# Finer attention hand-offs: half-tile sums, shared window loads, and rebalanced Pool, Vector and Scalar work in the fused two-layer convolution

A Trainium2 kernel in raw Bass, reviewed for correctness before it was run.

## The reference

~~~python
import numpy as np
import jax
import jax.numpy as jnp
def _softmax(x, axis=-1):
    return jax.nn.softmax(x, axis=axis)
def _gelu(x):
    return jax.nn.gelu(x, approximate=True)
def _silu(x):
    return jax.nn.silu(x)
def _sigmoid(x):
    return jax.nn.sigmoid(x)
def _layernorm(x, axis=-1, eps=1e-05):
    m = jnp.mean(x, axis=axis, keepdims=True)
    v = jnp.var(x, axis=axis, keepdims=True)
    return (x - m) / jnp.sqrt(v + eps)
def _scatter_add(tgt, idx, src, axis=0):
    return tgt.at[idx].add(src)
def _segment_sum(src, seg, n):
    return jax.ops.segment_sum(src, seg, n)
kernel_name = 'mk_conv_seq_d2_conv_nchw32_r4_3a845d'
def setup_inputs(seed: int=0):
    np.random.seed(seed)
    _w = jnp.asarray
    def _rec_inputs():
        import jax
        import jax.numpy as jnp
        _gk = jax.random.key(seed)
        x = 7.22e-05 + 1 * jax.random.normal(jax.random.fold_in(_gk, 1), (16, 32, 32, 32), jnp.float32)
        return x
    x = _rec_inputs()
    def _L0_conv_setup():
        import jax, jax.numpy as jnp
        import numpy as np
        B, C, H, W = (16, 32, 32, 32)
        K = 8
        HP, WP = (H // K, W // K)
        P = HP * WP
        key = jax.random.key(seed)
        k1, k2 = jax.random.split(key)
        x = jax.random.normal(k1, (B, C, H, W), dtype=jnp.float32)
        g_weight = jax.random.normal(k2, (C * P, C * P), dtype=jnp.float32) * (1.0 / np.sqrt(C * P))
        return {'x': x, 'g_weight': g_weight}
    _L0_conv_all = _L0_conv_setup()
    _L0_conv_in = {k: v for k, v in _L0_conv_all.items() if k in ('g_weight',)}
    del _L0_conv_all
    def _L1_conv_setup():
        import jax, jax.numpy as jnp
        import numpy as np
        from jax import lax
        SHIFTS = (1, 3)
        DN = ('NCHW', 'OIHW', 'NCHW')
        def _diff_kernels(C):
            w1 = np.array([[[-1, 0, 0], [0, 1, 0], [0, 0, 0]], [[0, -1, 0], [0, 1, 0], [0, 0, 0]], [[0, 0, -1], [0, 1, 0], [0, 0, 0]], [[0, 0, 0], [-1, 1, 0], [0, 0, 0]]], dtype=np.float32)
            w1 = w1.reshape(4, 1, 3, 3)
            w2 = w1[:, :, ::-1, ::-1].copy()
            k1 = jnp.asarray(np.tile(w1, (C, 1, 1, 1)))
            k2 = jnp.asarray(np.tile(w2, (C, 1, 1, 1)))
            return (k1, k2)
        def _dwconv(x, w, dilation, groups):
            return lax.conv_general_dilated(x, w, window_strides=(1, 1), padding='SAME', rhs_dilation=(dilation, dilation), feature_group_count=groups, dimension_numbers=DN)
        def _spatial_attention(cen):
            B, C, H, W = cen.shape
            k1, k2 = _diff_kernels(C)
            outs = []
            for shift in SHIFTS:
                o1 = _dwconv(cen, k1, shift, C)
                o2 = _dwconv(cen, k2, shift, C)
                prod = (o1 * o2).reshape(B, C, 4, H, W)
                outs.append(jnp.min(prod, axis=2))
            out = jnp.stack(outs, axis=-1)
            return jnp.max(out, axis=-1) + jnp.mean(out, axis=-1)
        key = jax.random.key(seed)
        k1, k2, k3 = jax.random.split(key, 3)
        B, C, H, W = (8, 32, 64, 64)
        cen = jax.random.normal(k1, (B, C, H, W), dtype=jnp.float32)
        mask = jnp.ones((B, 1, H, W), dtype=jnp.float32)
        dw_weight = jax.random.normal(k2, (C, 1, 3, 3), dtype=jnp.float32) * 0.1
        pw_weight = jax.random.normal(k3, (C, C, 1, 1), dtype=jnp.float32) * 0.1
        return {'cen': cen, 'mask': mask, 'dw_weight': dw_weight, 'pw_weight': pw_weight}
    _L1_conv_all = _L1_conv_setup()
    _L1_conv_in = {k: v for k, v in _L1_conv_all.items() if k in ('mask', 'dw_weight', 'pw_weight')}
    del _L1_conv_all
    return {'x': x, 'L0_conv_g_weight': _L0_conv_in['g_weight'], 'L1_conv_mask': _L1_conv_in['mask'], 'L1_conv_dw_weight': _L1_conv_in['dw_weight'], 'L1_conv_pw_weight': _L1_conv_in['pw_weight']}
def reference(x, L0_conv_g_weight, L1_conv_mask, L1_conv_dw_weight, L1_conv_pw_weight):
    import jax
    import jax.numpy as jnp
    def _L0_conv_ref(x, g_weight):
        import jax, jax.numpy as jnp
        import numpy as np
        B, C, H, W = (16, 32, 32, 32)
        K = 8
        HP, WP = (H // K, W // K)
        P = HP * WP
        n, c, Hh, Ww = x.shape
        k = K
        hp, wp = (Hh // k, Ww // k)
        p = hp * wp
        residual = x
        xp = x.reshape(n, c, hp, k, wp, k).transpose(0, 1, 2, 4, 3, 5)
        xf = xp.reshape(n, c * p, k, k)
        out = jnp.einsum('oi,nikj->nokj', g_weight, xf)
        out = out.reshape(n, c, hp, wp, k, k).transpose(0, 1, 2, 4, 3, 5).reshape(n, c, Hh, Ww)
        return out + residual
    def _L1_conv_ref(cen, mask, dw_weight, pw_weight):
        import jax, jax.numpy as jnp
        import numpy as np
        from jax import lax
        SHIFTS = (1, 3)
        DN = ('NCHW', 'OIHW', 'NCHW')
        def _diff_kernels(C):
            w1 = np.array([[[-1, 0, 0], [0, 1, 0], [0, 0, 0]], [[0, -1, 0], [0, 1, 0], [0, 0, 0]], [[0, 0, -1], [0, 1, 0], [0, 0, 0]], [[0, 0, 0], [-1, 1, 0], [0, 0, 0]]], dtype=np.float32)
            w1 = w1.reshape(4, 1, 3, 3)
            w2 = w1[:, :, ::-1, ::-1].copy()
            k1 = jnp.asarray(np.tile(w1, (C, 1, 1, 1)))
            k2 = jnp.asarray(np.tile(w2, (C, 1, 1, 1)))
            return (k1, k2)
        def _dwconv(x, w, dilation, groups):
            return lax.conv_general_dilated(x, w, window_strides=(1, 1), padding='SAME', rhs_dilation=(dilation, dilation), feature_group_count=groups, dimension_numbers=DN)
        def _spatial_attention(cen):
            B, C, H, W = cen.shape
            k1, k2 = _diff_kernels(C)
            outs = []
            for shift in SHIFTS:
                o1 = _dwconv(cen, k1, shift, C)
                o2 = _dwconv(cen, k2, shift, C)
                prod = (o1 * o2).reshape(B, C, 4, H, W)
                outs.append(jnp.min(prod, axis=2))
            out = jnp.stack(outs, axis=-1)
            return jnp.max(out, axis=-1) + jnp.mean(out, axis=-1)
        C = cen.shape[1]
        out = lax.stop_gradient(_spatial_attention(cen))
        g = _dwconv(out, dw_weight, 1, C)
        g = lax.conv_general_dilated(g, pw_weight, (1, 1), 'SAME', dimension_numbers=DN)
        out_mask = jax.nn.sigmoid(g)
        return cen * out_mask + cen
    def _gn(v, G=16, eps=1e-05):
        B_, C_, H_, W_ = v.shape
        g = v.reshape(B_, G, C_ // G, H_, W_)
        m = jnp.mean(g, axis=(2, 3, 4), keepdims=True)
        s = jnp.var(g, axis=(2, 3, 4), keepdims=True)
        return ((g - m) / jnp.sqrt(s + eps)).reshape(v.shape)
    def _ln_c(v, eps=1e-06):
        m = jnp.mean(v, axis=1, keepdims=True)
        s = jnp.var(v, axis=1, keepdims=True)
        return (v - m) / jnp.sqrt(s + eps)
    def _ln_t(v, eps=1e-05):
        m = jnp.mean(v, axis=-1, keepdims=True)
        s = jnp.var(v, axis=-1, keepdims=True)
        return (v - m) / jnp.sqrt(s + eps)
    def _to_tokens(v):
        B_, C_, H_, W_ = v.shape
        return v.reshape(B_, C_, H_ * W_).transpose(0, 2, 1)
    def _from_tokens(t, like):
        B_, C_, H_, W_ = like.shape
        return t.transpose(0, 2, 1).reshape(B_, C_, H_, W_)
    x = _L0_conv_ref(x, L0_conv_g_weight)
    x = _L1_conv_ref(x, L1_conv_mask, L1_conv_dw_weight, L1_conv_pw_weight)
    return x
_drawn_inputs = setup_inputs
def setup_inputs(seed=0):
    import zlib
    import numpy as np
    out = dict(_drawn_inputs(seed))
    spreads = {}
    factors = {}
    for name, (base, spread) in spreads.items():
        noise = np.random.default_rng([zlib.crc32(name.encode()), seed]).standard_normal(out[name].shape)
        drawn = base * np.exp(spread * noise) if base else spread * noise
        out[name] = jnp.asarray(drawn.astype(out[name].dtype))
    for name, factor in factors.items():
        out[name] = (out[name] * factor).astype(out[name].dtype)
    return out
~~~

## The kernel before

This version passed the check below.

~~~python
import concourse.bass as bass
from concourse import mybir
from contextlib import ExitStack
def build(nc, first, x, g_weight, taps, out):
    f32 = mybir.dt.float32
    ALU = mybir.AluOpType
    ACT = mybir.ActivationFunctionType
    N, C, H, W = 16, 32, 32, 32
    QUADS = 4
    P = QUADS * C
    G = N // QUADS
    HALF = G // 2
    K = 8
    HP, WP = H // K, W // K
    BANK = 512
    PAD = 3
    CW = W + 2 * PAD
    AW = W + 2
    TAPS = 3
    SHIFTS = (1, 3)
    DIRS = ((1, 1), (1, 0), (1, -1), (0, 1))
    ND = len(DIRS)
    PLANES = [(s * dy, s * dx) for s in SHIFTS for dy, dx in DIRS]
    NP = len(PLANES)
    SLOT_BANKS = 6
    SUM_BANK = 2
    SMALL = (0, 1, 2, 3, 4, 5, 0, 1)
    SMALL_NEXT = (2, 3, 4, 5, 0, 1, 2, 3)
    WIDE = (0, 2, 4, 0, 2, 2, 0, 4)
    WIDE_AFTER_SUM = (0, 0, 2, 4, 0, 2, 0, 4)
    SMALL_AFTER_SUM = (0, 1, 0, 1, 2, 3, 4, 5)
    SLOT_BANK = (SMALL, SMALL_NEXT, WIDE, WIDE_AFTER_SUM, WIDE_AFTER_SUM, SMALL_AFTER_SUM)
    S_ROWS = [(max(0, K * h - PAD), min(H, K * (h + 1) - PAD)) for h in [0] + list(range(HP + 1))]
    T = len(S_ROWS)
    S_IMGS = [(0, G // 2), (G // 2, G)] + [(0, G)] * (T - 2)
    PIECES = [(h, g0, g1, w) for h in range(HP) for g0, g1 in (S_IMGS[:2] if h == 0 else [(0, G)])
              for w in range(0, WP, 2)]
    CEN_FOR = [min(len(PIECES), 2 * (t + 1)) for t in range(T)]
    SR = BANK // (G * W)
    LAST = H // SR - 1
    V_ROWS = [(SR * s, SR * (s + 1)) for s in range(LAST)] + [(SR * LAST, H - SR // 2), (H - SR // 2, H)]
    STRIPS = len(V_ROWS)
    AFTER = [min(t for t in range(T) if S_IMGS[t][1] == G and S_ROWS[t][1] >= min(H, r1 + 1)) for _, r1 in V_ROWS]
    UNITS = [(0,), (1, 2), (3, 4), (5,), (6,), (7,), (8,)]
    UNIT_OF = [i for i, strips in enumerate(UNITS) for _ in strips]
    STAGE_OF = [0, 1, 2, 0, 3, 4, 5]
    N_STAGES = 3
    DVE_SUBTRACTS = [(0, 0), (0, 1), (0, 4)]
    PE_SUBTRACTS = [(3, 5), (4, 5)]
    MOVE_AFTER = {(0, 1): 2, (0, 3): 3, (1, 1): 4, (1, 3): 5, (1, 7): 6, (2, 0): 7, (2, 2): 8, (2, 4): 9}
    DIFFERENCE_AFTER = {(2, 6): 0, (2, 7): 1}
    GATE_AFTER = {(3, 5): 0, (4, 2): 1, (4, 7): 2}
    POOL_UNITS = 3
    RESULT_AFTER = [(3, NP - 1), (4, 4), (5, 2)]
    PE_SUMS = range(2, T - 1)
    SUM_BEFORE_STRIP = {0: 2, 3: 3, 5: 4}
    STORE_AFTER = {2: 0, 4: 1, 6: 2}
    N_WINDOWS = 3
    WARM_BEFORE_X = 2
    WARM_BEFORE_SUM = {}
    WARM_BEFORE_STRIP = {3: 1, 5: 2}
    with ExitStack() as ctx:
        def sb(name, shape):
            return ctx.enter_context(nc.sbuf_tensor(name, shape, f32))
        def sem(name):
            return ctx.enter_context(nc.semaphore(name))
        IN_WINDOW = QUADS * SR * G * AW
        stage_at = max(N_WINDOWS * IN_WINDOW, N * K * W + WP * HP * WP * C)
        early = sb("early", [P, stage_at + (N_STAGES - 1) * G * K * W])
        W_BAND = WP * WP * C
        X_HALF = QUADS * WP * HALF * K * K
        CHUNK = WP * C + QUADS * HALF * K * K
        x_at = WP * CHUNK
        w_at = x_at + X_HALF
        chunk = [early[:, k * CHUNK:(k + 1) * CHUNK] for k in range(WP)]
        chunk_w = [c[:, 0:WP * C].rearrange("p (m c) -> p m c", m=WP) for c in chunk]
        chunk_x = [c[:, WP * C:CHUNK].rearrange("p (q f) -> p q f", q=QUADS) for c in chunk]
        x_rest = early[:, x_at:w_at].rearrange("p (w q f) -> p w q f", q=QUADS, w=WP)
        w_rest = early[:, w_at:w_at + (HP - 1) * W_BAND].rearrange("p (h m k c) -> p h m k c", h=HP - 1, m=WP, k=WP)
        w_rest_diag = early[:, w_at:w_at + (HP - 1) * W_BAND].rearrange("p (h f) -> p h f", h=HP - 1)
        window = [early[:, i * IN_WINDOW:(i + 1) * IN_WINDOW].rearrange("p (q f) -> p q f", q=QUADS)
                  for i in range(N_WINDOWS)]
        stage_places = [stage_at, 2 * IN_WINDOW, stage_at + G * K * W]
        stage = [early[:, at:at + G * K * W] for at in stage_places]
        stage += [early[:, i * BANK:(i + 1) * BANK] for i in range(max(STAGE_OF) + 1 - N_STAGES)]
        cen = sb("cen", [P, H + 2 * PAD, G, CW])
        att = sb("att", [P, H + 2, G, AW])
        u = [sb(f"u{j}", [P, (H if dy else K) + dy, G, W + abs(dx)]) for j, (dy, dx) in enumerate(PLANES)]
        m1 = [sb(f"m1_{i}", [P, G * K * W]) for i in range(2)]
        m3 = sb("m3", [P, G * K * W])
        eye = sb("eye", [P, (2 * WP - 1) * P])
        minus = sb("minus", [P, P])
        warm_sigmoid = sb("warm_sigmoid", [P, 1])
        own = sb("own", [P, HP, C])
        taps_sb = sb("taps_sb", [P, 2, TAPS + C])
        wc = sb("wc", [P, 2, TAPS, C])
        slots = ctx.enter_context(nc.psum_tensor("slots", [P, SLOT_BANKS * BANK], f32))
        acc = ctx.enter_context(nc.psum_tensor("acc", [P, 2 * BANK], f32))
        chunk_loaded = [sem(f"chunk_loaded_{k}") for k in range(WP)]
        x_loaded = sem("x_loaded")
        w_loaded = sem("w_loaded")
        taps_loaded = sem("taps_loaded")
        window_loaded = [sem("window_loaded_0"), sem("window_loaded_1")]
        last_window_dve = sem("last_window_dve")
        last_window_act = sem("last_window_act")
        part_copied = sem("part_copied")
        windows_padded = sem("windows_padded")
        stored = [sem(f"stored_{i}") for i in range(len(stage))]
        eye_zeroed = sem("eye_zeroed")
        eye_ready = sem("eye_ready")
        cen_padded = sem("cen_padded")
        att_padded = sem("att_padded")
        own_zeroed = sem("own_zeroed")
        own_ready = sem("own_ready")
        minus_zeroed = sem("minus_zeroed")
        minus_ready = sem("minus_ready")
        chunk_ready = sem("chunk_ready")
        w_ready = sem("w_ready")
        subtracted = sem("subtracted")
        u_moved = sem("u_moved")
        wc_ready = sem("wc_ready")
        mixed = sem("mixed")
        cen_ready = sem("cen_ready")
        u_ready = sem("u_ready")
        u_ready_dve = sem("u_ready_dve")
        u_copied = sem("u_copied")
        multiplied = sem("multiplied")
        compared = sem("compared")
        summed = sem("summed")
        least = sem("least")
        m3_kept = sem("m3_kept")
        weighed = sem("weighed")
        att_ready = sem("att_ready")
        convolved = sem("convolved")
        sigmoid_ready = sem("sigmoid_ready")
        gate_ready = sem("gate_ready")
        gated_pool = sem("gated_pool")
        gated = sem("gated")
        def pixels(t):
            return (S_IMGS[t][1] - S_IMGS[t][0]) * (S_ROWS[t][1] - S_ROWS[t][0]) * W
        def u_new(j, t):
            dy = PLANES[j][0]
            r0, r1 = S_ROWS[t]
            return (r0 + (dy if r0 else 0), r1 + dy)
        def u_rows(j, r0, r1, col, t):
            base = 0 if PLANES[j][0] else S_ROWS[t][0]
            return u[j][:, r0 - base:r1 - base, slice(*S_IMGS[t]), col:col + W]
        def subtract(eng, j, t):
            dy, dx = PLANES[j]
            r0, r1 = u_new(j, t)
            g = slice(*S_IMGS[t])
            left, wide = PAD + min(0, dx), W + abs(dx)
            base = 0 if dy else S_ROWS[t][0]
            return eng.tensor_tensor(
                u[j][:, r0 - base:r1 - base, g],
                cen[:, PAD + r0:PAD + r1, g, left:left + wide],
                cen[:, PAD + r0 - dy:PAD + r1 - dy, g, left - dx:left - dx + wide], ALU.subtract)
        def here(j, t):
            return u_rows(j, *S_ROWS[t], max(0, -PLANES[j][1]), t)
        def ahead(j, t):
            dy, dx = PLANES[j]
            r0, r1 = S_ROWS[t]
            return u_rows(j, r0 + dy, r1 + dy, max(0, dx), t)
        def packed(ap, t):
            return ap[:, 0:pixels(t)].rearrange("p (y g x) -> p y g x", g=S_IMGS[t][1] - S_IMGS[t][0], x=W)
        def slot(j, t):
            at = SLOT_BANK[t][j] * BANK
            return slots[:, at:at + pixels(t)]
        def slot_px(j, t):
            return packed(slot(j, t), t)
        def n_compared(j, t):
            return NP * t - 2 * t + (ND - 1) * (j // ND) + j % ND
        def banks_of(j, t):
            return range(SLOT_BANK[t][j], SLOT_BANK[t][j] - (-pixels(t) // BANK))
        def wait_freed(eng, j, t):
            if j == "sum":
                eng.wait_ge(att_ready, t + 1)
            elif j == NP - 1 and t in PE_SUMS:
                eng.wait_ge(least, t - PE_SUMS[0] + 1)
            elif j == NP - 1:
                eng.wait_ge(att_ready, t + 1)
            elif j % ND == 0:
                eng.wait_ge(multiplied, NP * t + j + 1)
            else:
                eng.wait_ge(compared, n_compared(j, t))
        def wait_slot(eng, j, t):
            held = {}
            for t0 in range(max(0, t - 1), t + 1):
                for j0 in range(NP if t0 < t else j):
                    for bank in banks_of(j0, t0):
                        held[bank] = (j0, t0)
                if t0 < t and t0 in PE_SUMS:
                    held[SUM_BANK] = held[SUM_BANK + 1] = ("sum", t0)
            for j0, t0 in dict.fromkeys(held[bank] for bank in banks_of(j, t) if bank in held):
                wait_freed(eng, j0, t0)
        def x_images(k, q, g0):
            if g0:
                return x_rest[:, k, q]
            at = chunk_x[k][:, q]
            return bass.AP(tensor=at.tensor, offset=at.offset,
                           ap=[list(at.ap[0]), [x_rest[:, k, q].offset - at.offset, G // HALF], [1, HALF * K * K]])
        def first_mixed(w):
            n = HALF * K * K
            return acc[:, w * BANK:w * BANK + n] if w < 2 else slots[:, (w + 2) * BANK:(w + 2) * BANK + n]
        def mixed_px(g0, g1, w):
            if g1 == HALF:
                return first_mixed(w).rearrange("p (g y x) -> p g y x", g=HALF, x=K)
            at = w * G * K * K
            return acc[:, at + g0 * K * K:at + g1 * K * K].rearrange("p (g y x) -> p g y x", g=g1 - g0, x=K)
        def cen_px(h, g0, g1, w):
            return cen[:, PAD + K * h:PAD + K * (h + 1), g0:g1, PAD + K * w:PAD + K * (w + 1)].rearrange(
                "p y g x -> p g y x")
        def att_px(t):
            r0, r1 = S_ROWS[t]
            return att[:, 1 + r0:1 + r1, slice(*S_IMGS[t]), 1:1 + W]
        def conv_bank(s):
            n = G * (V_ROWS[s][1] - V_ROWS[s][0]) * W
            if s >= LAST:
                return slots[:, BANK * (s - LAST):BANK * (s - LAST) + n]
            return acc[:, (s + 1) % 2 * BANK:((s + 1) % 2 + 1) * BANK]
        def unit_conv(i):
            return acc[:] if len(UNITS[i]) == 2 else conv_bank(UNITS[i][0])
        def unit_px(ap):
            return ap.rearrange("p (y g x) -> p y g x", g=G, x=W)
        def unit_rows(i):
            return V_ROWS[UNITS[i][0]][0], V_ROWS[UNITS[i][-1]][1]
        def staged(i):
            r0, r1 = unit_rows(i)
            return unit_px(stage[STAGE_OF[i]][:, 0:G * (r1 - r0) * W])
        def cen_rows(i):
            r0, r1 = unit_rows(i)
            return cen[:, PAD + r0:PAD + r1, :, PAD:PAD + W]
        def result(eng, i):
            eng.wait_ge(gate_ready, i + 1)
            return eng.tensor_tensor(staged(i), staged(i), cen_rows(i), ALU.mult)
        PARTS = QUADS * TAPS
        DVE_LAST, ACT_LAST, POOL_LAST = range(0, 6), range(6, 10), range(10, PARTS)
        def last_part(n, early_rows=False):
            q, dy = divmod(n, TAPS)
            first = SR * LAST + dy
            y0, y1 = max(0, S_ROWS[T - 1][0] + 1 - first), min(SR, H + 1 - first)
            return [(window[2][C * dy:C * (dy + 1), q, G * AW * a:G * AW * b],
                     att[C * q:C * (q + 1), first + a:first + b].rearrange("p y g x -> p (y g x)"))
                    for a, b in ([(0, y0), (y1, SR)] if early_rows else [(y0, y1)]) if b > a]
        EARLY_PARTS = sum(len(last_part(n, early_rows=True)) for n in range(PARTS))
        def window_source(s, q):
            first = att[C * q:C * (q + 1), SR * s:SR * (s + 1)].rearrange("p y g x -> p (y g x)")
            return bass.AP(tensor=first.tensor, offset=first.offset,
                           ap=[list(first.ap[0]), [G * AW, TAPS], list(first.ap[1])])
        block = ctx.enter_context(nc.Block())
        @block.sync
        def _(sp):
            for k in (0, 2):
                sp.dma_start(chunk[k], first[:, k * CHUNK:(k + 1) * CHUNK]).then_inc(chunk_loaded[k], 16)
            sp.dma_start(taps_sb[:].rearrange("p a f -> p (a f)"), taps[:, :]).then_inc(taps_loaded, 16)
            sp.wait_ge(chunk_loaded[0], 16)
            sp.dma_start(early[:, x_at:w_at], x[:, :]).then_inc(x_loaded, 16)
            sp.dma_start(early[:, w_at:w_at + (HP - 1) * W_BAND], g_weight[:, :]).then_inc(w_loaded, 16)
            def store(i):
                r0, r1 = unit_rows(i)
                if i < POOL_UNITS:
                    sp.wait_ge(gated_pool, i + 1)
                else:
                    sp.wait_ge(gated, i - POOL_UNITS + 1)
                sp.dma_start(out[:, G * r0 * W:G * r1 * W],
                             stage[STAGE_OF[i]][:, 0:G * (r1 - r0) * W]).then_inc(stored[STAGE_OF[i]], 16)
            sp.wait_ge(att_padded, 1)
            sp.wait_ge(mixed, len(PIECES))
            n = N_WINDOWS * IN_WINDOW
            r = -(-n // ((WP - 1) * P))
            sp.dma_start(early[TAPS * C:P, 0:n].rearrange("p (r f) -> p r f", r=r),
                         eye[TAPS * C:P, 0:n // r].rearrange("p (r f) -> p r f", r=1).to_broadcast(
                             [P - TAPS * C, r, n // r])).then_inc(windows_padded, 16)
            for s in range(LAST):
                sp.wait_ge(att_ready, AFTER[s] + 1)
                if s >= 2:
                    sp.wait_ge(convolved, s - 1)
                for q in range(QUADS):
                    sp.dma_start(window[s % 2][0:TAPS * C, q], window_source(s, q)
                                 ).then_inc(window_loaded[s % 2], 16)
                if s in STORE_AFTER:
                    store(STORE_AFTER[s])
            for i in range(len(STORE_AFTER), len(UNITS)):
                store(i)
            for k in range(len(stage)):
                sp.wait_ge(stored[k], 16 * STAGE_OF.count(k))
        @block.gpsimd
        def _(pool):
            nc.gpsimd.memset(eye[:], 0.0).then_inc(eye_zeroed, 1)
            pool.wait_ge(eye_zeroed, 1)
            mid = eye[:, (WP - 1) * P:WP * P]
            nc.gpsimd.affine_select(out=mid, in_=mid, compare_op=ALU.not_equal, fill=1.0, base=0,
                                    pattern=[[-1, P]], channel_multiplier=1).then_inc(eye_ready, 1)
            nc.gpsimd.memset(own[:], 0.0).then_inc(own_zeroed, 1)
            pool.wait_ge(own_zeroed, 1)
            nc.gpsimd.affine_select(out=own[:], in_=own[:], compare_op=ALU.not_equal, fill=1.0, base=0,
                                    pattern=[[-1, HP], [-HP, C]], channel_multiplier=1).then_inc(own_ready, 1)
            nc.gpsimd.memset(minus[:], 0.0).then_inc(minus_zeroed, 1)
            pool.wait_ge(minus_zeroed, 1)
            nc.gpsimd.affine_select(out=minus[:], in_=minus[:], compare_op=ALU.not_equal, fill=-1.0, base=0,
                                    pattern=[[-1, P]], channel_multiplier=1).then_inc(minus_ready, 1)
            for edge in (att[:, 0], att[:, H + 1], att[:, 1:H + 1, :, 0], att[:, 1:H + 1, :, W + 1]):
                last = nc.gpsimd.memset(edge, 0.0)
            last.then_inc(att_padded, 1)
            pool.wait_ge(cen_padded, 1)
            for t in range(T):
                pool.wait_ge(cen_ready, CEN_FOR[t])
                if t == 0:
                    pool.wait_ge(u_ready_dve, 2)
                for j in range(NP):
                    if (t, j) not in DVE_SUBTRACTS + PE_SUBTRACTS:
                        if PLANES[j][0] == 0 and t >= 1:
                            pool.wait_ge(multiplied, NP * (t - 1) + j + 1)
                        subtract(nc.gpsimd, j, t).then_inc(u_ready, 1)
                    if (t, j) in RESULT_AFTER:
                        result(pool, RESULT_AFTER.index((t, j))).then_inc(gated_pool, 1)
                if t == 0:
                    pool.wait_ge(w_loaded, 16)
                    diag = bass.AP(tensor=w_rest_diag.tensor, offset=w_rest_diag.offset,
                                   ap=[list(w_rest_diag.ap[0]), [W_BAND, HP - 1], [(WP + 1) * C, WP], [1, C]])
                    nc.gpsimd.tensor_tensor(
                        diag, diag, own[:, 1:HP].rearrange("p h (r c) -> p h r c", r=1).to_broadcast(
                            [P, HP - 1, WP, C]), ALU.add).then_inc(w_ready, 1)
            pool.wait_ge(att_ready, T - 1)
            pool.wait_ge(stored[1], 16)
            pool.wait_ge(u_ready, NP * T - len(DVE_SUBTRACTS) - len(PE_SUBTRACTS))
            pool.wait_ge(gated_pool, POOL_UNITS)
            n_copied = 0
            for n in range(PARTS):
                for dst, src in last_part(n, early_rows=True):
                    if n_copied:
                        pool.wait_ge(part_copied, n_copied)
                    nc.gpsimd.tensor_copy(dst, src).then_inc(part_copied, 1)
                    n_copied += 1
            pool.wait_ge(att_ready, T)
            for n in POOL_LAST:
                for dst, src in last_part(n):
                    pool.wait_ge(part_copied, n_copied)
                    nc.gpsimd.tensor_copy(dst, src).then_inc(part_copied, 1)
                    n_copied += 1
        @block.scalar
        def _(act):
            for k in (1, 3):
                act.dma_start(chunk[k], first[:, k * CHUNK:(k + 1) * CHUNK]).then_inc(chunk_loaded[k], 16)
            act.wait_ge(eye_ready, 1)
            nc.scalar.activation(warm_sigmoid[:], eye[:, 0:1], ACT.Sigmoid)
            def move_mixed(i):
                h, g0, g1, w0 = PIECES[i]
                if i == 0:
                    act.wait_ge(cen_padded, 1)
                act.wait_ge(mixed, i + 1)
                for w in (w0, w0 + 1):
                    last = nc.scalar.activation(cen_px(h, g0, g1, w), mixed_px(g0, g1, w), ACT.Copy)
                last.then_inc(cen_ready, 1)
            def copy_ahead(j, t):
                n_dve = len([p for p in DVE_SUBTRACTS if p <= (t, j)])
                n_pe = len([p for p in PE_SUBTRACTS if p <= (t, j)])
                if (t, j) in DVE_SUBTRACTS:
                    act.wait_ge(u_ready_dve, n_dve)
                elif (t, j) in PE_SUBTRACTS:
                    act.wait_ge(u_moved, n_pe)
                else:
                    act.wait_ge(u_ready, NP * t + j + 1 - n_dve - n_pe)
                wait_slot(act, j, t)
                nc.scalar.activation(slot_px(j, t), ahead(j, t), ACT.Copy).then_inc(u_copied, 1)
            def move_difference(i):
                t, j = PE_SUBTRACTS[i]
                r0, r1 = u_new(j, t)
                act.wait_ge(subtracted, i + 1)
                nc.scalar.activation(u[j][:, r0:r1].rearrange("p y g x -> p (y g x)"), acc[:],
                                     ACT.Copy).then_inc(u_moved, 1)
            def keep_m3(t):
                act.wait_ge(compared, n_compared(NP - 1, t))
                nc.scalar.activation(m3[:, 0:pixels(t)], slot(NP - 1, t), ACT.Copy).then_inc(m3_kept, 1)
            def gate(i):
                at = unit_conv(i)
                act.wait_ge(convolved, UNITS[i][-1] + 1)
                nc.scalar.activation(at, at, ACT.Sigmoid).then_inc(sigmoid_ready, 1)
                if i >= POOL_UNITS:
                    return
                act.wait_ge(sigmoid_ready, i + 1)
                if STAGE_OF[i] in STAGE_OF[:i]:
                    act.wait_ge(stored[STAGE_OF[i]], 16 * STAGE_OF[:i].count(STAGE_OF[i]))
                nc.scalar.activation(staged(i), unit_px(at), ACT.Copy, bias=1.0).then_inc(gate_ready, 1)
            move_mixed(0)
            for t in range(T):
                for j in range(NP):
                    copy_ahead(j, t)
                    if j == 0 and t - 1 in PE_SUMS:
                        keep_m3(t - 1)
                    if (t, j) in MOVE_AFTER:
                        move_mixed(MOVE_AFTER[t, j])
                    if (t, j) in DIFFERENCE_AFTER:
                        move_difference(DIFFERENCE_AFTER[t, j])
                    if (t, j) in GATE_AFTER:
                        gate(GATE_AFTER[t, j])
            act.wait_ge(att_ready, T)
            act.wait_ge(stored[1], 16)
            for n in ACT_LAST:
                for dst, src in last_part(n):
                    last = nc.scalar.activation(dst, src, ACT.Copy)
            last.then_inc(last_window_act, 1)
            for i in range(len(GATE_AFTER), len(UNITS)):
                gate(i)
        @block.vector
        def _(dve):
            for edge in (cen[:, 0:PAD], cen[:, PAD + H:],
                         cen[:, PAD:PAD + H, :, 0:PAD], cen[:, PAD:PAD + H, :, PAD + W:]):
                last = nc.vector.memset(edge, 0.0)
            last.then_inc(cen_padded, 1)
            dve.wait_ge(own_ready, 1)
            for k in range(WP):
                dve.wait_ge(chunk_loaded[k], 16)
                nc.vector.tensor_tensor(chunk_w[k][:, k], chunk_w[k][:, k], own[:, 0], ALU.add).then_inc(chunk_ready, 1)
            dve.wait_ge(taps_loaded, 16)
            for a in range(2):
                nc.vector.scalar_tensor_tensor(
                    wc[:, a], taps_sb[:, a, TAPS:].rearrange("p (r c) -> p r c", r=1).to_broadcast([P, TAPS, C]), -0.5,
                    taps_sb[:, a, 0:TAPS].rearrange("p (k r) -> p k r", r=1).to_broadcast([P, TAPS, C]),
                    ALU.mult, ALU.mult).then_inc(wc_ready, 1)
            h, g0, g1, w0 = PIECES[1]
            dve.wait_ge(mixed, 2)
            for w in (w0, w0 + 1):
                last = nc.vector.tensor_copy(cen_px(h, g0, g1, w), mixed_px(g0, g1, w))
            last.then_inc(cen_ready, 1)
            def multiply(j, t):
                dve.wait_ge(u_copied, NP * t + j + 1)
                if j % ND == 0:
                    m = (m1[t % 2], m3)[j // ND]
                    nc.vector.tensor_tensor(packed(m, t), slot_px(j, t), here(j, t),
                                            ALU.mult).then_inc(multiplied, 1)
                else:
                    nc.vector.tensor_tensor(slot_px(j, t), slot_px(j, t), here(j, t),
                                            ALU.mult).then_inc(multiplied, 1)
            def compare(j, t):
                n = pixels(t)
                m = (m1[t % 2], m3)[j // ND]
                dve.wait_ge(multiplied, NP * t + j + 1)
                if j % ND > 1:
                    dve.wait_ge(compared, n_compared(j, t) - 1)
                dst = slot(j, t) if j == NP - 1 else m[:, 0:n]
                nc.vector.tensor_tensor(dst, slot(j, t), m[:, 0:n], ALU.max).then_inc(compared, 1)
            def take_least(t):
                dve.wait_ge(m3_kept, t - PE_SUMS[0] + 1)
                dve.wait_ge(compared, n_compared(NP - 1, t))
                nc.vector.tensor_tensor(att_px(t), packed(m1[t % 2], t), slot_px(NP - 1, t), ALU.min).then_inc(least, 1)
            def finish(t):
                dve.wait_ge(least, t - PE_SUMS[0] + 1)
                dve.wait_ge(summed, t - PE_SUMS[0] + 1)
                at = slots[:, SUM_BANK * BANK:(SUM_BANK + 2) * BANK]
                nc.vector.scalar_tensor_tensor(att_px(t), att_px(t), 2.0, packed(at, t),
                                               ALU.mult, ALU.add).then_inc(att_ready, 1)
            dve.wait_ge(cen_ready, CEN_FOR[0])
            for j in range(2):
                subtract(nc.vector, j, 0).then_inc(u_ready_dve, 1)
            n_weighed = 0
            for t in range(T):
                for what, j in (("m", 0), ("least", t - 1), ("m", 1), ("finish", t - 1), ("x", 1), ("m", 2), ("m", 3),
                                ("x", 2), ("m", 4), ("x", 3), ("m", 5), ("m", 6), ("x", 5), ("m", 7), ("x", 6),
                                ("x", 7)):
                    if what == "m":
                        if (t, j + 2) in DVE_SUBTRACTS:
                            dve.wait_ge(cen_ready, CEN_FOR[t])
                            subtract(nc.vector, j + 2, t).then_inc(u_ready_dve, 1)
                        multiply(j, t)
                    elif what == "x":
                        compare(j, t)
                    elif t - 1 in PE_SUMS:
                        (take_least if what == "least" else finish)(t - 1)
                if t in PE_SUMS:
                    continue
                n = pixels(t)
                dve.wait_ge(compared, n_compared(NP - 1, t))
                nc.vector.scalar_tensor_tensor(m3[:, 0:n], m1[t % 2][:, 0:n], 3.0, slot(NP - 1, t), ALU.mult,
                                               ALU.add).then_inc(weighed, 1)
                nc.vector.scalar_tensor_tensor(slot(NP - 1, t), slot(NP - 1, t), 3.0, m1[t % 2][:, 0:n], ALU.mult,
                                               ALU.add).then_inc(weighed, 1)
                n_weighed += 2
                dve.wait_ge(weighed, n_weighed)
                nc.vector.tensor_tensor(att_px(t), slot_px(NP - 1, t), packed(m3, t), ALU.min).then_inc(att_ready, 1)
            for n in DVE_LAST:
                if n == DVE_LAST[0]:
                    dve.wait_ge(att_ready, T)
                    dve.wait_ge(stored[1], 16)
                for dst, src in last_part(n):
                    last = nc.vector.tensor_copy(dst, src)
            last.then_inc(last_window_dve, 1)
            for i in range(POOL_UNITS, len(UNITS)):
                dve.wait_ge(sigmoid_ready, i + 1)
                if STAGE_OF[i] in STAGE_OF[:i]:
                    dve.wait_ge(stored[STAGE_OF[i]], 16 * STAGE_OF[:i].count(STAGE_OF[i]))
                nc.vector.scalar_tensor_tensor(staged(i), unit_px(unit_conv(i)), 1.0, cen_rows(i),
                                               ALU.add, ALU.mult).then_inc(gated, 1)
        @block.tensor
        def _(pe):
            pe.wait_ge(eye_ready, 1)
            def warm(n, at):
                for _ in range(n):
                    nc.tensor.matmul(at, eye[:, 0:P], eye[:, 0:BANK], start=True, stop=True)
            warm(WARM_BEFORE_X, acc[:, 0:BANK])
            ident = eye[:, (WP - 1) * P:WP * P]
            for k in range(WP):
                pe.wait_ge(chunk_ready, k + 1)
                for w in range(WP):
                    for q in range(QUADS):
                        last = nc.tensor.matmul(
                            first_mixed(w)[C * q:C * (q + 1)],
                            chunk_w[k][:, w], chunk_x[k][:, q], start=k == 0, stop=k == WP - 1)
                    if k == WP - 1 and w % 2 == 1:
                        last.then_inc(mixed, 1)
            for i, (h, g0, g1, w0) in enumerate(PIECES):
                if i < 2:
                    continue
                pe.wait_ge(x_loaded, 16)
                if h >= 1:
                    pe.wait_ge(w_ready, 1)
                pe.wait_ge(cen_ready, max(2, i - 1))
                for w in (w0, w0 + 1):
                    for k in range(WP):
                        for q in range(QUADS):
                            at = w * G * K * K
                            last = nc.tensor.matmul(
                                acc[C * q:C * (q + 1), at + g0 * K * K:at + g1 * K * K],
                                w_rest[:, h - 1, w, k] if h else chunk_w[k][:, w], x_images(k, q, g0),
                                start=k == 0, stop=k == WP - 1)
                last.then_inc(mixed, 1)
            pe.wait_ge(cen_ready, len(PIECES))
            def difference(i):
                t, j = PE_SUBTRACTS[i]
                dy, dx = PLANES[j]
                r0, r1 = u_new(j, t)
                if i == 0:
                    pe.wait_ge(minus_ready, 1)
                else:
                    pe.wait_ge(u_moved, i)
                for b, r in enumerate(range(r0, r1, SR)):
                    for weights, y in ((ident, PAD + r), (minus, PAD + r - dy)):
                        last = nc.tensor.matmul(acc[:, b * BANK:(b + 1) * BANK], weights[:],
                                                cen[:, y:y + SR, :, PAD:PAD + W], start=weights is ident,
                                                stop=weights is minus)
                last.then_inc(subtracted, 1)
            for i in range(len(PE_SUBTRACTS)):
                difference(i)
            def add_maxima(t):
                n = pixels(t)
                banks = [(b, min(n, b + BANK)) for b in range(0, n, BANK)]
                if t in WARM_BEFORE_SUM:
                    pe.wait_ge(multiplied, NP * t + NP - 2)
                    warm(WARM_BEFORE_SUM[t], conv_bank(0))
                pe.wait_ge(compared, n_compared(max(i for i in range(NP) if SUM_BANK in banks_of(i, t)), t))
                for m in (m1[t % 2], m3):
                    if m is m3:
                        pe.wait_ge(m3_kept, t - PE_SUMS[0] + 1)
                    for b0, b1 in banks:
                        last = nc.tensor.matmul(slots[:, SUM_BANK * BANK + b0:SUM_BANK * BANK + b1], ident,
                                                m[:, b0:b1], start=m is not m3, stop=m is m3)
                last.then_inc(summed, 1)
            def convolve(s):
                if 2 <= s < LAST:
                    pe.wait_ge(gate_ready, UNIT_OF[s - 2] + 1)
                at = conv_bank(s)
                warm(WARM_BEFORE_STRIP.get(s, 0), at)
                if s == 0:
                    pe.wait_ge(wc_ready, 2)
                    pe.wait_ge(u_moved, len(PE_SUBTRACTS))
                    pe.wait_ge(windows_padded, 16)
                if s >= LAST:
                    pe.wait_ge(part_copied, EARLY_PARTS + len(POOL_LAST))
                    pe.wait_ge(last_window_dve, 1)
                    pe.wait_ge(last_window_act, 1)
                    src_window, weights = window[2], wc[:, 1]
                else:
                    pe.wait_ge(window_loaded[s % 2], 16 * QUADS * (s // 2 + 1))
                    src_window, weights = window[s % 2], wc[:, 0]
                r0, r1 = V_ROWS[s]
                y0 = r0 % SR
                for i in range(TAPS):
                    for q in range(QUADS):
                        src = src_window[:, q].rearrange("p (y g x) -> p y g x", g=G, x=AW)
                        last = nc.tensor.matmul(at[C * q:C * (q + 1)], weights[:, i, :],
                                                src[:, y0:y0 + r1 - r0, :, i:i + W],
                                                start=i == 0, stop=i == TAPS - 1)
                last.then_inc(convolved, 1)
            for s in range(STRIPS):
                if s in SUM_BEFORE_STRIP:
                    add_maxima(SUM_BEFORE_STRIP[s])
                convolve(s)
_OUT = ((128, 4096), "float32")
def kernel(**inputs):
    import numpy as _np
    import concourse.bacc as _bacc
    from concourse import mybir as _mybir
    from concourse.bass_utils import run_bass_kernel_spmd as _run
    nc = _bacc.Bacc("TRN2", target_bir_lowering=False, num_devices=1)
    x = _np.asarray(inputs["x"]).reshape(2, 2, 4, 32, 4, 8, 4, 8)
    x = x.transpose(3, 4, 0, 6, 2, 1, 5, 7).reshape(128, 2, 4, 512)
    gw = _np.asarray(inputs["L0_conv_g_weight"]).reshape(32, 4, 4, 32, 4, 4)
    gw = gw.transpose(3, 4, 1, 2, 5, 0).reshape(128, 4, 4, 4, 32)
    first = _np.concatenate([gw[:, 0].transpose(0, 2, 1, 3).reshape(128, 4, 128), x[:, 0]], axis=2).reshape(128, 2560)
    x = x[:, 1].reshape(128, 2048)
    gw = gw[:, 1:].reshape(128, 1536)
    dw = _np.asarray(inputs["L1_conv_dw_weight"]).reshape(32, 3, 3)
    pw = _np.asarray(inputs["L1_conv_pw_weight"]).reshape(32, 32)
    taps = _np.zeros((128, 2, 35), _np.float32)
    for dy in range(3):
        for a, rows in enumerate((slice(dy, 96, 3), slice(32 * dy, 32 * (dy + 1)))):
            taps[rows, a, 0:3] = dw[:, dy]
            taps[rows, a, 3:] = pw.T
    taps = taps.reshape(128, 70)
    arrays, args = {}, []
    for name, a in (("first", first), ("x", x), ("g_weight", gw), ("taps", taps)):
        a = _np.ascontiguousarray(a)
        arrays[f"in_{name}_dram"] = a
        args.append(nc.dram_tensor(f"in_{name}_dram", a.shape, _mybir.dt.from_np(a.dtype), kind="ExternalInput").ap())
    shape, dtype = _OUT
    dt = _mybir.dt.from_np(_np.dtype(dtype))
    args.append(nc.dram_tensor("out_0_dram", shape, dt, kind="ExternalOutput").ap())
    build(nc, *args)
    r = _run(nc, [arrays], core_ids=[0])
    out = _np.asarray(r.results[0]["out_0_dram"]).reshape(4, 32, 32, 4, 32)
    return _np.ascontiguousarray(out.transpose(3, 0, 1, 2, 4)).reshape(16, 32, 32, 32)
~~~

## The change

The change shortens waits along the chain from differences to attention map to convolution strips. The maxima sum, the kept `m3` copy and the final attention write are split into two four-row halves, so a strip that needs only the first half can load its window earlier. Loads for strips 5 and 6 are shared between the SP and ACT queues, the diagonal add on the weights is split so band 1 is ready sooner, and one early subtract moves from Vector to Pool. Gates, products and warm-up matmuls move to new places in the schedule.

~~~diff
--- before.py
+++ after.py
@@ -40,26 +40,30 @@
     LAST = H // SR - 1
     V_ROWS = [(SR * s, SR * (s + 1)) for s in range(LAST)] + [(SR * LAST, H - SR // 2), (H - SR // 2, H)]
     STRIPS = len(V_ROWS)
     AFTER = [min(t for t in range(T) if S_IMGS[t][1] == G and S_ROWS[t][1] >= min(H, r1 + 1)) for _, r1 in V_ROWS]
+    AFTER_ROW = [min(H, r1 + 1) for _, r1 in V_ROWS]
     UNITS = [(0,), (1, 2), (3, 4), (5,), (6,), (7,), (8,)]
     UNIT_OF = [i for i, strips in enumerate(UNITS) for _ in strips]
     STAGE_OF = [0, 1, 2, 0, 3, 4, 5]
     N_STAGES = 3
-    DVE_SUBTRACTS = [(0, 0), (0, 1), (0, 4)]
+    DVE_SUBTRACTS = [(0, 0), (0, 4)]
     PE_SUBTRACTS = [(3, 5), (4, 5)]
     MOVE_AFTER = {(0, 1): 2, (0, 3): 3, (1, 1): 4, (1, 3): 5, (1, 7): 6, (2, 0): 7, (2, 2): 8, (2, 4): 9}
     DIFFERENCE_AFTER = {(2, 6): 0, (2, 7): 1}
-    GATE_AFTER = {(3, 5): 0, (4, 2): 1, (4, 7): 2}
+    GATE_AFTER = {(3, 6): 0, (4, 1): 1, (4, 7): 2}
+    KEEP_AFTER = {3: 0, 4: 0, 5: 1}
     POOL_UNITS = 3
-    RESULT_AFTER = [(3, NP - 1), (4, 4), (5, 2)]
+    RESULT_AFTER = [(4, 1), (4, 6), (5, 4)]
+    OWN_AFTER = {(0, 3): (1, 2), (0, NP - 1): (2, HP)}
     PE_SUMS = range(2, T - 1)
     SUM_BEFORE_STRIP = {0: 2, 3: 3, 5: 4}
     STORE_AFTER = {2: 0, 4: 1, 6: 2}
     N_WINDOWS = 3
-    WARM_BEFORE_X = 2
+    WARM_BEFORE_X = 1
     WARM_BEFORE_SUM = {}
-    WARM_BEFORE_STRIP = {3: 1, 5: 2}
+    WARM_BEFORE_STRIP = {1: 2, 3: 3, 5: 5}
+    ACT_WINDOWS = {(5, 2): [(5, 2), (5, 3)], (5, 5): [(6, 2), (6, 3)]}
     with ExitStack() as ctx:
         def sb(name, shape):
             return ctx.enter_context(nc.sbuf_tensor(name, shape, f32))
         def sem(name):
@@ -169,17 +173,26 @@
         def slot_px(j, t):
             return packed(slot(j, t), t)
         def n_compared(j, t):
             return NP * t - 2 * t + (ND - 1) * (j // ND) + j % ND
+        def n_att(t):
+            return t + 1 + len([i for i in PE_SUMS if i <= t])
+        def n_att_strip(s):
+            t = AFTER[s]
+            first_half = t in PE_SUMS and AFTER_ROW[s] <= S_ROWS[t][0] + SR
+            return n_att(t) - (1 if first_half else 0)
+        def half_rows(t, b):
+            r0 = S_ROWS[t][0] + SR * b
+            return att[:, 1 + r0:1 + r0 + SR, :, 1:1 + W]
         def banks_of(j, t):
             return range(SLOT_BANK[t][j], SLOT_BANK[t][j] - (-pixels(t) // BANK))
         def wait_freed(eng, j, t):
             if j == "sum":
-                eng.wait_ge(att_ready, t + 1)
+                eng.wait_ge(att_ready, n_att(t))
             elif j == NP - 1 and t in PE_SUMS:
                 eng.wait_ge(least, t - PE_SUMS[0] + 1)
             elif j == NP - 1:
-                eng.wait_ge(att_ready, t + 1)
+                eng.wait_ge(att_ready, n_att(t))
             elif j % ND == 0:
                 eng.wait_ge(multiplied, NP * t + j + 1)
             else:
                 eng.wait_ge(compared, n_compared(j, t))
@@ -246,8 +259,9 @@
         def window_source(s, q):
             first = att[C * q:C * (q + 1), SR * s:SR * (s + 1)].rearrange("p y g x -> p (y g x)")
             return bass.AP(tensor=first.tensor, offset=first.offset,
                            ap=[list(first.ap[0]), [G * AW, TAPS], list(first.ap[1])])
+        ACT_PARTS = [part for parts in ACT_WINDOWS.values() for part in parts]
         block = ctx.enter_context(nc.Block())
         @block.sync
         def _(sp):
             for k in (0, 2):
@@ -271,14 +285,15 @@
             sp.dma_start(early[TAPS * C:P, 0:n].rearrange("p (r f) -> p r f", r=r),
                          eye[TAPS * C:P, 0:n // r].rearrange("p (r f) -> p r f", r=1).to_broadcast(
                              [P - TAPS * C, r, n // r])).then_inc(windows_padded, 16)
             for s in range(LAST):
-                sp.wait_ge(att_ready, AFTER[s] + 1)
+                sp.wait_ge(att_ready, n_att_strip(s))
                 if s >= 2:
                     sp.wait_ge(convolved, s - 1)
                 for q in range(QUADS):
-                    sp.dma_start(window[s % 2][0:TAPS * C, q], window_source(s, q)
-                                 ).then_inc(window_loaded[s % 2], 16)
+                    if (s, q) not in ACT_PARTS:
+                        sp.dma_start(window[s % 2][0:TAPS * C, q], window_source(s, q)
+                                     ).then_inc(window_loaded[s % 2], 16)
                 if s in STORE_AFTER:
                     store(STORE_AFTER[s])
             for i in range(len(STORE_AFTER), len(UNITS)):
                 store(i)
@@ -301,28 +316,31 @@
                                     pattern=[[-1, P]], channel_multiplier=1).then_inc(minus_ready, 1)
             for edge in (att[:, 0], att[:, H + 1], att[:, 1:H + 1, :, 0], att[:, 1:H + 1, :, W + 1]):
                 last = nc.gpsimd.memset(edge, 0.0)
             last.then_inc(att_padded, 1)
+            def add_own(h0, h1):
+                at = w_rest_diag[:, h0 - 1:h1 - 1]
+                diag = bass.AP(tensor=at.tensor, offset=at.offset,
+                               ap=[list(at.ap[0]), [W_BAND, h1 - h0], [(WP + 1) * C, WP], [1, C]])
+                pool.wait_ge(w_loaded, 16)
+                return nc.gpsimd.tensor_tensor(
+                    diag, diag, own[:, h0:h1].rearrange("p h (r c) -> p h r c", r=1).to_broadcast(
+                        [P, h1 - h0, WP, C]), ALU.add)
             pool.wait_ge(cen_padded, 1)
             for t in range(T):
                 pool.wait_ge(cen_ready, CEN_FOR[t])
                 if t == 0:
-                    pool.wait_ge(u_ready_dve, 2)
+                    pool.wait_ge(u_ready_dve, 1)
                 for j in range(NP):
                     if (t, j) not in DVE_SUBTRACTS + PE_SUBTRACTS:
                         if PLANES[j][0] == 0 and t >= 1:
                             pool.wait_ge(multiplied, NP * (t - 1) + j + 1)
                         subtract(nc.gpsimd, j, t).then_inc(u_ready, 1)
                     if (t, j) in RESULT_AFTER:
                         result(pool, RESULT_AFTER.index((t, j))).then_inc(gated_pool, 1)
-                if t == 0:
-                    pool.wait_ge(w_loaded, 16)
-                    diag = bass.AP(tensor=w_rest_diag.tensor, offset=w_rest_diag.offset,
-                                   ap=[list(w_rest_diag.ap[0]), [W_BAND, HP - 1], [(WP + 1) * C, WP], [1, C]])
-                    nc.gpsimd.tensor_tensor(
-                        diag, diag, own[:, 1:HP].rearrange("p h (r c) -> p h r c", r=1).to_broadcast(
-                            [P, HP - 1, WP, C]), ALU.add).then_inc(w_ready, 1)
-            pool.wait_ge(att_ready, T - 1)
+                    if (t, j) in OWN_AFTER:
+                        add_own(*OWN_AFTER[t, j]).then_inc(w_ready, 1)
+            pool.wait_ge(att_ready, n_att(T - 2))
             pool.wait_ge(stored[1], 16)
             pool.wait_ge(u_ready, NP * T - len(DVE_SUBTRACTS) - len(PE_SUBTRACTS))
             pool.wait_ge(gated_pool, POOL_UNITS)
             n_copied = 0
@@ -331,9 +349,9 @@
                     if n_copied:
                         pool.wait_ge(part_copied, n_copied)
                     nc.gpsimd.tensor_copy(dst, src).then_inc(part_copied, 1)
                     n_copied += 1
-            pool.wait_ge(att_ready, T)
+            pool.wait_ge(att_ready, n_att(T - 1))
             for n in POOL_LAST:
                 for dst, src in last_part(n):
                     pool.wait_ge(part_copied, n_copied)
                     nc.gpsimd.tensor_copy(dst, src).then_inc(part_copied, 1)
@@ -370,9 +388,11 @@
                 nc.scalar.activation(u[j][:, r0:r1].rearrange("p y g x -> p (y g x)"), acc[:],
                                      ACT.Copy).then_inc(u_moved, 1)
             def keep_m3(t):
                 act.wait_ge(compared, n_compared(NP - 1, t))
-                nc.scalar.activation(m3[:, 0:pixels(t)], slot(NP - 1, t), ACT.Copy).then_inc(m3_kept, 1)
+                for b in range(2):
+                    half = slice(b * BANK, (b + 1) * BANK)
+                    nc.scalar.activation(m3[:, half], slot(NP - 1, t)[:, half], ACT.Copy).then_inc(m3_kept, 1)
             def gate(i):
                 at = unit_conv(i)
                 act.wait_ge(convolved, UNITS[i][-1] + 1)
                 nc.scalar.activation(at, at, ACT.Sigmoid).then_inc(sigmoid_ready, 1)
@@ -385,17 +405,22 @@
             move_mixed(0)
             for t in range(T):
                 for j in range(NP):
                     copy_ahead(j, t)
-                    if j == 0 and t - 1 in PE_SUMS:
+                    if t - 1 in PE_SUMS and j == KEEP_AFTER[t]:
                         keep_m3(t - 1)
+                    for s, q in ACT_WINDOWS.get((t, j), []):
+                        act.wait_ge(att_ready, n_att_strip(s))
+                        act.wait_ge(convolved, s - 1)
+                        act.dma_start(window[s % 2][0:TAPS * C, q], window_source(s, q)
+                                      ).then_inc(window_loaded[s % 2], 16)
                     if (t, j) in MOVE_AFTER:
                         move_mixed(MOVE_AFTER[t, j])
                     if (t, j) in DIFFERENCE_AFTER:
                         move_difference(DIFFERENCE_AFTER[t, j])
                     if (t, j) in GATE_AFTER:
                         gate(GATE_AFTER[t, j])
-            act.wait_ge(att_ready, T)
+            act.wait_ge(att_ready, n_att(T - 1))
             act.wait_ge(stored[1], 16)
             for n in ACT_LAST:
                 for dst, src in last_part(n):
                     last = nc.scalar.activation(dst, src, ACT.Copy)
@@ -440,25 +465,28 @@
                     dve.wait_ge(compared, n_compared(j, t) - 1)
                 dst = slot(j, t) if j == NP - 1 else m[:, 0:n]
                 nc.vector.tensor_tensor(dst, slot(j, t), m[:, 0:n], ALU.max).then_inc(compared, 1)
             def take_least(t):
-                dve.wait_ge(m3_kept, t - PE_SUMS[0] + 1)
+                dve.wait_ge(m3_kept, 2 * (t - PE_SUMS[0] + 1))
                 dve.wait_ge(compared, n_compared(NP - 1, t))
                 nc.vector.tensor_tensor(att_px(t), packed(m1[t % 2], t), slot_px(NP - 1, t), ALU.min).then_inc(least, 1)
             def finish(t):
                 dve.wait_ge(least, t - PE_SUMS[0] + 1)
-                dve.wait_ge(summed, t - PE_SUMS[0] + 1)
-                at = slots[:, SUM_BANK * BANK:(SUM_BANK + 2) * BANK]
-                nc.vector.scalar_tensor_tensor(att_px(t), att_px(t), 2.0, packed(at, t),
-                                               ALU.mult, ALU.add).then_inc(att_ready, 1)
+                for b in range(2):
+                    dve.wait_ge(summed, 2 * (t - PE_SUMS[0]) + b + 1)
+                    at = slots[:, (SUM_BANK + b) * BANK:(SUM_BANK + b + 1) * BANK]
+                    nc.vector.scalar_tensor_tensor(
+                        half_rows(t, b), half_rows(t, b), 2.0, at.rearrange("p (y g x) -> p y g x", g=G, x=W),
+                        ALU.mult, ALU.add).then_inc(att_ready, 1)
             dve.wait_ge(cen_ready, CEN_FOR[0])
-            for j in range(2):
-                subtract(nc.vector, j, 0).then_inc(u_ready_dve, 1)
+            subtract(nc.vector, 0, 0).then_inc(u_ready_dve, 1)
             n_weighed = 0
             for t in range(T):
-                for what, j in (("m", 0), ("least", t - 1), ("m", 1), ("finish", t - 1), ("x", 1), ("m", 2), ("m", 3),
-                                ("x", 2), ("m", 4), ("x", 3), ("m", 5), ("m", 6), ("x", 5), ("m", 7), ("x", 6),
-                                ("x", 7)):
+                begin = [("m", 0), ("least", t - 1), ("m", 1), ("finish", t - 1)]
+                if t == T - 1:
+                    begin = [("m", 0), ("m", 1), ("least", t - 1), ("finish", t - 1)]
+                for what, j in begin + [("x", 1), ("m", 2), ("m", 3), ("x", 2), ("m", 4), ("x", 3), ("m", 5), ("m", 6),
+                                        ("x", 5), ("m", 7), ("x", 6), ("x", 7)]:
                     if what == "m":
                         if (t, j + 2) in DVE_SUBTRACTS:
                             dve.wait_ge(cen_ready, CEN_FOR[t])
                             subtract(nc.vector, j + 2, t).then_inc(u_ready_dve, 1)
@@ -479,9 +507,9 @@
                 dve.wait_ge(weighed, n_weighed)
                 nc.vector.tensor_tensor(att_px(t), slot_px(NP - 1, t), packed(m3, t), ALU.min).then_inc(att_ready, 1)
             for n in DVE_LAST:
                 if n == DVE_LAST[0]:
-                    dve.wait_ge(att_ready, T)
+                    dve.wait_ge(att_ready, n_att(T - 1))
                     dve.wait_ge(stored[1], 16)
                 for dst, src in last_part(n):
                     last = nc.vector.tensor_copy(dst, src)
             last.then_inc(last_window_dve, 1)
@@ -512,9 +540,9 @@
                 if i < 2:
                     continue
                 pe.wait_ge(x_loaded, 16)
                 if h >= 1:
-                    pe.wait_ge(w_ready, 1)
+                    pe.wait_ge(w_ready, min(h, 2))
                 pe.wait_ge(cen_ready, max(2, i - 1))
                 for w in (w0, w0 + 1):
                     for k in range(WP):
                         for q in range(QUADS):
@@ -548,14 +576,15 @@
                     pe.wait_ge(multiplied, NP * t + NP - 2)
                     warm(WARM_BEFORE_SUM[t], conv_bank(0))
                 pe.wait_ge(compared, n_compared(max(i for i in range(NP) if SUM_BANK in banks_of(i, t)), t))
                 for m in (m1[t % 2], m3):
-                    if m is m3:
-                        pe.wait_ge(m3_kept, t - PE_SUMS[0] + 1)
-                    for b0, b1 in banks:
+                    for b, (b0, b1) in enumerate(banks):
+                        if m is m3:
+                            pe.wait_ge(m3_kept, 2 * (t - PE_SUMS[0]) + b + 1)
                         last = nc.tensor.matmul(slots[:, SUM_BANK * BANK + b0:SUM_BANK * BANK + b1], ident,
                                                 m[:, b0:b1], start=m is not m3, stop=m is m3)
-                last.then_inc(summed, 1)
+                        if m is m3:
+                            last.then_inc(summed, 1)
             def convolve(s):
                 if 2 <= s < LAST:
                     pe.wait_ge(gate_ready, UNIT_OF[s - 2] + 1)
                 at = conv_bank(s)
~~~

## The check

The check is the build for the chip, then a run in the instruction-level simulator with its race detector on. The run must end, and the outputs must be finite and agree with the reference within bounds. The ways it can end:

A. it passes
B. a data race: two accesses to the same memory (SBUF, PSUM or DRAM) that nothing orders, a PSUM bank conflict among them
C. a semaphore race: a wait that different increments can meet, or an increment or clear that is not ordered with a wait and can change what the wait sees
D. deadlock or hang: instructions wait on each other for ever, whether the build finds the cycle, the simulator stops, or the run times out
E. NaN or inf turns up in an output or on the way
F. wrong values: finite, but they differ from the reference by more than the check allows
G. a read of memory that was never written or still holds another tile's data, or an access out of bounds
H. the build refuses the kernel: no space, an operand or instruction that the hardware rules do not allow, or a check of the builder such as low-precision accumulation
I. the chip stops the program with an error

## The review, before the run

Basic numbers: `S_ROWS` is (0,5),(0,5),(5,13),(13,21),(21,29),(29,32), T=6, `PE_SUMS` is 2..4, and `AFTER` is 1,2,2,3,3,4,4,5,5.

**att_ready.** Vector increments once for t=0, 1 and 5 and twice for t=2..4, so the total is 9. `n_att` gives 1,2,4,6,8,9, which matches. `n_att_strip` gives 2,3,4,5,6,7,8 for strips 0..6. Strip 1 at value 3 reads image rows 3..8, and the first half of t=2 ends at row 8. Strips 3 and 5 read up to rows 16 and 24, while the second halves write from rows 17 and 25. The DMA read and the Vector write are therefore disjoint. Every old `att_ready` wait was converted, including `wait_freed` for "sum", Pool, ACT and `DVE_LAST`.

**m3 and the sum banks.** `keep_m3` adds two to `m3_kept`; `take_least` waits for 2(t-1), and PE waits for `2 * (t - PE_SUMS[0]) + b + 1`. `summed` follows the same count. Vector may read bank 2 while PE writes bank 3, which are different banks. Banks 2 and 3 are refilled by ACT only after `n_att(t)`, so both halves have been read. `m3` is next written by multiply 4 of the following trip, after `finish` has waited for both sums. Slot 7 (banks 4 and 5) is freed by `least`, which follows both ACT copies.

**Last trip.** Vector now runs m0, m1, least, finish. ACT copies (5,0) and (5,1), then keeps m3, then copies (5,2). Copy (5,2) needs `multiplied` 41, which is m0. Its window wait `att_ready` 7 needs only m0, m1, `m3_kept` and PE's sum, all available before that point. No cycle.

**Shared window loads.** This place deserves the least trust: `window_loaded` now receives increments from two queues.
- Window 1 gets 64 for each of strips 1, 3 and 5; PE waits for 192, the full total.
- Window 0 gets 256 in all, and PE waits for 256.
- ACT waits for `convolved` s-1 (4 and 5), so the previous strip in that window has been consumed and its increments are complete. No wait can be met by a partial mix.
- `(s, q) not in ACT_PARTS` removes exactly the loads that ACT issues.
- Att padding reaches ACT through SP, the window DMA, PE and `convolved`.

**u counts.** With `DVE_SUBTRACTS` of two entries, Pool does 6+8+8+7+7+8 = 44, equal to its final wait. ACT waits for 1 at (0,1), 4 at (0,5), 28 at (3,6) and 37 at (5,0); all match Pool's order. Pool's `u_ready_dve` 1 still comes after Vector's `own_ready` wait, so the read of `own` stays ordered.

**w_ready.** `add_own(1, 2)` covers band index 0 and `add_own(2, 4)` covers indices 1 and 2. PE's `min(h, 2)` agrees, and the regions are disjoint. Each call waits for `w_loaded`. The size-one band dimension keeps matching shapes.

**Gates, results, stores.**
- gate(0) at (3,6) needs strip 0, and gate(1) at (4,1) needs strips 1 and 2; the t=3 sum comes after strip 2 on PE and does not wait for gate(1).
- store(0) holds SP before window 3 until Pool (4,1), which needs only `gate_ready` 1 and earlier products.
- gate(2) at (4,7) needs strips 3 and 4; their windows need Pool (4,1) and the t=3 finish, both earlier.
- result(1) at (4,6) and result(2) at (5,4) follow gates already passed by ACT. No cycle found.

**Warm matmuls.** Strips 1, 3 and 5 all use acc bank 0. Strip 1 comes after the `u_moved` wait in strip 0; strips 3 and 5 come after `gate_ready` 2 and 3. The conv matmuls then start with `start=i == 0`.

**Numerics.** Each half's att rows and sum bank match the (y g x) packing, and the formula is unchanged. No new memory is read unwritten.

Chances: A 89%, B 3%, C 3%, D 2%, E 0.5%, F 1%, G 0.5%, H 0.8%, I 0.2%.
Forecast: A.

## The result

The version passed the check. It also gave the right result on a Trainium2 chip.

## Which parts matter

Each of these was run through the same check:

- the change without its part at lines 309 to 335 (from `pool.wait_ge(u_ready_dve, 2)`) of the kernel before: deadlocked ("DeadlockException: Deadlock detected! / simulate(): machine quiescent with 31 timeline(s) still parked — deadlock: /   core 0 I-141: parked on SemWait { wait: SyncWait { sync_type: semaphore, id: 135, ant_name: Some("u_ready_dve"), wait_mode: sem_ge_imm, wait_value: Some(2), wait_reg: None }, receive_overhead_ns: 35 }")
- the change without its part at lines 374 to 444 (from `nc.scalar.activation(m3[:, 0:pixels(t)], slot(NP - 1, t), ACT.Copy).th`) of the kernel before: deadlocked ("DeadlockException: Deadlock detected! / simulate(): machine quiescent with 26 timeline(s) still parked — deadlock: /   core 0 I-1093: parked on DeviceAcquire { device: Engine { engine: PE, component: WAIT_STAGE }, role: OTHER, parts: DeviceParts { mask: 65535, mode: 0 } }")
- the change without its part at lines 449 to 557 (from `dve.wait_ge(summed, t - PE_SUMS[0] + 1)`) of the kernel before: failed with a data race ("RaceCondition: Single-core race (core 0) / WRITE(u1) without proper synchronization with prior op WRITE(u1) which is DVE instruction #14, but this WRITE is only synchronized with DVE instructions through #13. / Prior Instruction I-491 : DVE TensorTensor out=[dt.float32@u1_set:[[4224, 128], [128, 6], [1, 64]]] in=[dt.float32@cen_set+459:[[5776, 128], [152, 6], [38, 2], [1, 32]], dt.float32@cen_set+307:[[5776, 128], [152, 6], [38, 2], [1, 32]]] op=AluOpType.subtract  update:S[u_ready_dve]++1")

## Why

**One early subtract moved from Vector to Pool.** `DVE_SUBTRACTS` now has two entries.
- Vector does `subtract(nc.vector, 0, 0)` before its loop, and Pool waits for `u_ready_dve` 1.
- Without the Pool part (lines 309 to 335), Pool waits for 2 before its first subtract, (0,1). ACT's copy (0,1) waits for `u_ready` 1 from that subtract.
- In Vector's list, m1 stands before m2, and m2 carries the second subtract, (0,4). Vector waits in m1 for `u_copied` 2 from ACT. The cycle closes, and the message names `u_ready_dve` with value 2.
- Without the Vector and PE part (lines 449 to 557), Vector still makes two subtracts while the list gives (0,1) to Pool. Both write `u1`, Pool knows only Vector's first subtract, and the detector reports the two writes.

**m3 in halves.** `keep_m3` adds two per trip, and PE waits for `2 * (t - PE_SUMS[0]) + b + 1`. Without the ACT part (lines 374 to 444) it adds one.
- In `add_maxima(2)`, PE waits for `m3_kept` 2 at the second half.
- ACT's next addition is `keep_m3(3)`, after copy (4,0). Before that, copy (3,2) needs banks 2 and 3 and waits for `att_ready` 4.
- Vector gives that in `finish(2)`, second half, which waits for `summed` 2 from PE.
- That cycle is counted from the code. The printed message names one instruction, I-1093, waiting to acquire PE's wait stage, and no semaphore.

**Placing `keep_m3` in the last trip.** `KEEP_AFTER` puts it after (5,1). For its slot, copy (5,2) reuses bank 0 and waits for m0, which stood before `least` already; the change moves m1 ahead of `least` in this trip. With the value 3, copy (5,3) would wait for compare 1 of trip 5, which stands behind `take_least(4)`, itself waiting for `m3_kept`: a deadlock (not run).

**Loads after half a tile.** Strips 1, 3 and 5 wait for `att_ready` 3, 5 and 7. Strip 1 reads image rows 3 to 8; the first half of trip 2 ends at row 8, and the second writes 9 to 12. Strip 2 reads rows 7 to 12 and waits for 4. Subtracting one there as well would let the load race with the second half (not run).

**Loads from two queues.** Strips 5 and 6 each add 64 to their window's semaphore, half from SP and half from ACT. PE waits for the full totals, 192 and 256. `act.wait_ge(convolved, s - 1)` names the strip that last used the window. In this order `gate(2)` at (4,7) has already made ACT wait for `convolved` 5, so these two waits, for 4 and 5, are met when ACT comes to them. The ACT loads also sit after `keep_m3(4)`. At (5,0) they would wait for `att_ready` 7, which needs that copy (not run).

**Weights.** `add_own` raises `w_ready` twice, and `min(h, 2)` waits for the call that covers the band.

**Warm matmuls.** Strips 1, 3 and 5 use `acc` bank 0, after `u_moved` or `gate_ready` has covered its last reader. An entry for strip 0 would stand before the `u_moved` wait and would lean on the `m3_kept` wait in `add_maxima(2)` instead, since `keep_m3(2)` follows both `move_difference` calls on ACT (not run).

**Not settled.** Each part left out breaks a count before any shared load is reached. The runs therefore show that the parts depend on each other, but do not test the half-tile loads, the shared loads or the warm counts alone. No timing is shown.

## On a chip

This version gave the right result on a Trainium2 chip, which is shown above; how many runs that covers is not shown. A simulator pass alone does not fix the arrival order of DMA increments from two queues. The page "DMA: Bandwidth & Descriptors" in the Trainium skill warns that two transfers in flight on one semaphore can fill a partial count, and here, by the code, PE waits for full totals and a window's next loads wait for `convolved`.

## The review in hindsight

The forecast was right. Two steps carried it: the full recount of `att_ready` (1,2,4,6,8,9 for trips, 2 to 8 for strips) with the row ranges beside it, and the check that window totals of 192 and 256 cannot be met by a partial mix. The trace of the last trip, with copy (5,2) needing only m0, ruled out one possible deadlock. The `u_ready_dve` and `m3_kept` counts it named are among those that the left-out parts upset.

One step is loose. It says that result(1) and result(2) "follow gates already passed by ACT". Pool and ACT run separately, so a place in one list does not show that the other engine has passed its own. What closes the point is that ACT can reach gate(1) at (4,1) without Pool's result at (4,6), and gate(2) at (4,7) without Pool's result at (5,4). The warm matmuls were checked for strips 1, 3 and 5, which are all the strips that `WARM_BEFORE_STRIP` names.

## What to carry to other kernels

When a counted hand-off is split into halves or moved to another engine, recount every wait on that semaphore on every engine: here a part left out on one side gave a deadlock twice and a double write once. Where one engine both feeds and waits on a chain, check that its feeding instruction stands before its own wait in code order. When two DMA queues raise one semaphore, check that each wait is for the full total and that the next loads on it are held until the consumer has finished.
